# A change to a kernel

A Trainium2 kernel in raw Bass. Each change is traced through the code before it is run; then its result is given, and at the end why.

## The inputs

The reference program's inputs, by name, type and shape:

~~~text
x: float32 [16, 256, 128]
ctx_1024: float32 [16, 1601, 128]
fside_BxSxS2_0: float32 [16, 256, 1601]
mask_BxSxS2_ik1: int32 [16, 256, 1601]
L0_attn_W_qkv: float32 [384, 128]
L0_attn_b_qkv: float32 [384]
L0_attn_W_out: float32 [128, 128]
L0_attn_b_out: float32 [128]
L0_attn_weight_q: float32 [16, 3, 8]
L0_attn_weight_v: float32 [16, 3, 8]
L0_xattn_wq_k: float32 [128, 128]
L0_xattn_wq_b: float32 [128]
L0_xattn_wk_k: float32 [128, 128]
L0_xattn_wk_b: float32 [128]
L0_xattn_wv_k: float32 [128, 128]
L0_xattn_wv_b: float32 [128]
L0_xattn_wo_k: float32 [128, 128]
L0_xattn_wo_b: float32 [128]
L0_ffn_router_W: float32 [128, 15]
L0_ffn_router_b: float32 [15]
L0_ffn_sW1: float32 [128, 128]
L0_ffn_sb1: float32 [128]
L0_ffn_sW2: float32 [128, 128]
L0_ffn_sb2: float32 [128]
L0_ffn_eW1: float32 [15, 128, 128]
L0_ffn_eb1: float32 [15, 128]
L0_ffn_eW2: float32 [15, 128, 128]
L0_ffn_eb2: float32 [15, 128]
~~~

## The kernel

This version passes the check below. Parts that the changes do not touch are left out, as marked.

~~~python
from contextlib import ExitStack
import concourse.bass as bass
from concourse import mybir
F32 = mybir.dt.float32
BF16 = mybir.dt.bfloat16
I32 = mybir.dt.int32
ALU = mybir.AluOpType
ACT = mybir.ActivationFunctionType
AX_X = mybir.AxisListType.X
P = 128
EPS = 1e-5
TT = 4
# ... lines 13 to 21 left out
    def sb(self, name, shape, dt=F32):
        return self.stack.enter_context(self.nc.sbuf_tensor(f"{self.name}_{name}", shape, dt))
    def ps(self, name, shape, dt=F32):
        return self.stack.enter_context(self.nc.psum_tensor(f"{self.name}_{name}", shape, dt))
    def sem(self, name):
        return self.stack.enter_context(self.nc.semaphore(f"{self.name}_{name}"))
def pass_wait(eng, passed):
    eng.sem_inc(passed, 1)
def row_bcast(vec, n=P):
    return vec.rearrange("(a m) -> a m", a=1).to_broadcast([n, vec.shape[0]])
def column(vec):
    return vec.rearrange("(m a) -> m a", a=1)
def make_identity(pool, ident, zeroed, made):
    pool.memset(ident[:, :], 0.0).then_inc(zeroed, 1)
    pool.wait_ge(zeroed, 1)
    pool.affine_select(out=ident[:, :], in_=ident[:, :], compare_op=ALU.not_equal, fill=1.0,
                       base=0, pattern=[[-1, P]], channel_multiplier=1).then_inc(made, 1)
def wavelet_pass(nc, x, W_qkv, b_qkv, W_out, b_out, weight_q, weight_v, x1_dram):
    B, L, D = x.shape
    H, M, Dh = weight_q.shape
    chunks = B * L // CH
# ... lines 43 to 45 left out
    with Scope(nc, "wav") as s:
        ident = s.sb("ident", [P, P])
# ... lines 48 to 78 left out
        x1 = [s.sb(f"x1{u}", [P, TT, P]) for u in range(2)]
# ... lines 80 to 85 left out
        zeroed, ident_made, eps_set = s.sem("zeroed"), s.sem("ident_made"), s.sem("eps_set")
# ... lines 87 to 102 left out
        for k, w in enumerate((weight_q, weight_v)):
            loads.append((wqv_rows[:, k, :].rearrange("m (h d) -> m h d", h=H), w.rearrange("h m d -> m h d")))
# ... lines 105 to 114 left out
        def _(pool):
            make_identity(pool, ident, zeroed, ident_made)
            pool.memset(eps[:, :], EPS).then_inc(eps_set, 1)
            pool.memset(ones[:, :], 1.0).then_inc(eps_set, 1)
            pool.sem_inc(x1_free, 2)
            with pool.Fori(0, chunks // 2) as i:
                for u in range(2):
                    c = i * 2 + u
                    pool.wait_ge(x1_ready, c + 1)
                    pool.dma_start(x1_t[bass.ds(c, 1)].rearrange("c p t d -> (c p) t d"), x1[u][:, :, :]).then_inc(stored[u], 16)
                    pool.wait_ge(stored[u], i * 16 + 16)
                    pool.sem_inc(x1_free, 1)
        @block.tensor
        def _(pe):
            def turn(c, u):
# ... lines 130 to 132 left out
                for t in range(TT):
                    last = pe.transpose(ps_x[:, t * P:(t + 1) * P], xin[u][:, t, :], ident[:, :])
# ... lines 135 to 138 left out
            for k in range(3):
                pe.transpose(ps_w[:, k * P:(k + 1) * P], w_nat[:, k, :], ident[:, :])
            for k in range(2):
                last = pe.transpose(ps_w[:, 3 * P + k * M:3 * P + (k + 1) * M], wqv_rows[:, k, :], ident[0:M, 0:M])
# ... lines 143 to 151 left out
            def finish(c, u):
                pe.wait_ge(mixed_ready, c + 1)
                for t in range(TT):
# ... lines 155 to 157 left out
                    last = pe.matmul(ps_o[u][:, tile], xT[u][:, tile], ident[:, :], start=False, stop=True)
# ... lines 159 to 171 left out
        def _(act):
            def front(c, u):
# ... lines 174 to 176 left out
                act.activation(xT[u][:, :], ps_x[:, :], ACT.Copy).then_inc(xT_copied, 1)
                act.wait_ge(xT_copied, c + 1)
                act.sem_inc(x_free, 1)
# ... lines 180 to 188 left out
            act.sem_inc(x_free, 2)
# ... lines 190 to 201 left out
        def _(dve):
# ... lines 203 to 207 left out
            dve.tensor_tensor(w_c[:, :], wqv_c[:, 0:M], wqv_c[:, M:2 * M], ALU.mult).then_inc(step, 1)
            dve.wait_ge(step, 1)
            dve.tensor_scalar(coef[:, 0:2], w_c[:, 0:2], S ** 9, None, ALU.mult).then_inc(step, 1)
            dve.tensor_scalar(coef[:, 2:3], w_c[:, 2:3], S ** 6, None, ALU.mult).then_inc(step, 1)
            STEPS = 16
            def wavelet(c, u):
# ... lines 214 to 218 left out
                dve.tensor_tensor(d1[:, :, :], q[:, :, 0::2], q[:, :, 1::2], ALU.subtract).then_inc(step, 1)
                dve.wait_ge(step, at + 1)
                dve.tensor_tensor(a2[:, :, :], a1[:, :, 0::2], a1[:, :, 1::2], ALU.add).then_inc(step, 1)
                dve.tensor_tensor(d2[:, :, :], a1[:, :, 0::2], a1[:, :, 1::2], ALU.subtract).then_inc(step, 1)
                dve.wait_ge(step, at + 3)
                dve.tensor_tensor(a3[:, :, :], a2[:, :, 0::2], a2[:, :, 1::2], ALU.add).then_inc(step, 1)
                dve.tensor_tensor(d3[:, :, :], a2[:, :, 0::2], a2[:, :, 1::2], ALU.subtract).then_inc(step, 1)
                dve.scalar_tensor_tensor(out=p3[:, :], in0=d1[:, 0, :], scalar=S ** 3, in1=d1[:, 1, :],
                                         op0=ALU.mult, op1=ALU.mult).then_inc(step, 1)
                dve.wait_ge(step, at + 4)
                dve.scalar_tensor_tensor(out=p2[:, :], in0=d2[:, 0, :], scalar=coef[:, 2:3], in1=d2[:, 1, :],
                                         op0=ALU.mult, op1=ALU.mult).then_inc(step, 1)
                dve.wait_ge(step, at + 6)
                dve.scalar_tensor_tensor(out=p1[:, :], in0=d3[:, 0, :], scalar=coef[:, 1:2], in1=d3[:, 1, :],
                                         op0=ALU.mult, op1=ALU.mult).then_inc(step, 1)
                dve.scalar_tensor_tensor(out=p0[:, :], in0=a3[:, 0, :], scalar=coef[:, 0:1], in1=a3[:, 1, :],
                                         op0=ALU.mult, op1=ALU.mult).then_inc(step, 1)
                dve.wait_ge(step, at + 10)
                dve.tensor_tensor(r1[:, 0::2], p0[:, :], p1[:, :], ALU.add).then_inc(step, 1)
                dve.tensor_tensor(r1[:, 1::2], p0[:, :], p1[:, :], ALU.subtract).then_inc(step, 1)
                dve.wait_ge(step, at + 12)
                dve.tensor_tensor(r2[:, 0::2], r1[:, :], p2[:, :], ALU.add).then_inc(step, 1)
                dve.tensor_tensor(r2[:, 1::2], r1[:, :], p2[:, :], ALU.subtract).then_inc(step, 1)
                dve.wait_ge(step, at + 14)
                dve.tensor_tensor(mixed[u][:, 0::2], r2[:, :], p3[:, :], ALU.add).then_inc(step, 1)
                dve.tensor_tensor(mixed[u][:, 1::2], r2[:, :], p3[:, :], ALU.subtract).then_inc(step, 1)
                dve.wait_ge(step, at + 16)
                dve.sem_inc(mixed_ready, 1)
            def normalize(c, u):
                dve.wait_ge(o_ready, c + 1)
                for t in range(TT):
                    last = dve.bn_stats(stats[:, t, :], ps_o[u][:, t * P:(t + 1) * P])
                last.then_inc(stats_ready, 1)
                dve.wait_ge(stats_ready, c + 1)
                pass_wait(dve, passed)
                for t in range(TT):
                    last = dve.bn_aggr(mv[:, t, :], stats[:, t, :])
                last.then_inc(var_ready, 1)
                dve.wait_ge(std_ready, c + 1)
                dve.reciprocal(rstd[:, :], std[:, :]).then_inc(rstd_ready, 1)
                dve.wait_ge(rstd_ready, c + 1)
                dve.wait_ge(x1_free, c + 1)
                for t in range(TT):
                    last = dve.tensor_scalar(x1[u][:, t, :], ps_o[u][:, t * P:(t + 1) * P], mv[:, t, 0:1], rstd[:, t:t + 1],
                                             ALU.subtract, ALU.mult)
                last.then_inc(x1_ready, 1)
            wavelet(0, 0)
            with dve.Fori(0, PAIRS) as i:
                for u in range(2):
                    wavelet(i * 2 + (u + 1), 1 - u)
                    normalize(i * 2 + u, u)
            wavelet(chunks - 1, 1)
            normalize(chunks - 2, 0)
            normalize(chunks - 1, 1)
class CrossShapes:
    G, HG, DH, LAG, RING = 4, 4, 8, 3, 4
    MASKED = 72
    TOP = 96
    DVE_TILES = (6, 8, 10, 12)
    FILLS = ((0, 9), (0, 10), (0, 12), (1, 1))
    SWEEPS = ((0, 1), (2, 3), (4, 5), (6, 7), (8, 9), (10, 11), (12,), (13, 14), (15,), (), (), (), ())
def cross_jobs(first, last):
    jobs = {(g, t): [] for g in range(4) for t in range(13)}
    jobs[0, 2].append("f5")
# ... lines 283 to 291 stand in the diff
        for k, slot in enumerate([(0, 11), (0, 12), (1, 0), (1, 1)]):
            jobs[slot].append(f"k{k}")
        for k, slot in enumerate([(1, 12), (2, 4), (2, 12), (3, 3)]):
            jobs[slot].append(f"v{k}")
        jobs[1, 2].append("x1")
        jobs[1, 3].append("q")
        jobs[1, 4].append("count")
        jobs[1, 8].append("total")
        jobs[1, 10].append("row")
        for k in range(5):
            jobs[3, (5, 7, 8, 11, 12)[k]].append(f"f{k}")
    for g in range(4):
        if not (last and g == 3):
            jobs[g, 9].insert(0, "top")
    return jobs
PREPARE = (["ctx0", "ctx1", "ctx2", "ctx3", "x1"] + [f"k{k}" for k in range(4)]
           + ["q", "count", "total", "row"] + [f"v{k}" for k in range(4)] + [f"f{k}" for k in range(5)] + ["top"])
def cross_pass(nc, ctx, gate, mask, wq, bq, wk, bk, wv, bv, wo, bo, x1_dram, y2_dram):
    C = CrossShapes
    B, SK, D = ctx.shape
    SQ = gate.shape[1]
    QT = SQ // P
# ... lines 314 to 317 left out
    G, HG, DH, LAG, RING, MASKED, TOP = C.G, C.HG, C.DH, C.LAG, C.RING, C.MASKED, C.TOP
    H = G * HG
    UNITS = HG * QT * 2
    NEG = -998244352.0
    TWO_ONES = 1.0019378662109375
    SCALE = DH ** -0.5
    VW = H * (DH + 1) + 24
    SLOTS = G * KT
    N_DVE = len(C.DVE_TILES)
    N_POOL = KT - N_DVE
    with Scope(nc, "x") as s:
        ident = s.sb("ident", [P, P])
# ... lines 330 to 336 stand in the diff
        wo_sb = s.sb("wo_sb", [P, G, P])
        b_rows = s.sb("b_rows", [1, 2, P])
        b_perm = s.sb("b_perm", [1, 2, P])
        b_qk = s.sb("b_qk", [P, 2])
        bv_sb = s.sb("bv_sb", [P, P])
        bo_sb = s.sb("bo_sb", [P, P])
        nat = s.sb("nat", [P, QT, SK])
# ... lines 344 to 348 left out
        q_f = s.sb("q_f", [P, SQ])
        q_part = [s.sb(f"q_part{n}", [P, SQ], BF16) for n in range(3)]
        k_aug = s.sb("k_aug", [P, H, PK], BF16)
        q_aug = [s.sb(f"q_aug{u}", [P, H, SQ], BF16) for u in range(2)]
        neg = [s.sb(f"neg{u}", [P, QT, PK], BF16) for u in range(2)]
        gate_T = s.sb("gate_T", [P, KT, SQ])
        values = [s.sb(f"values{u}", [P, KT, VW]) for u in range(2)]
        x1_nat = [s.sb(f"x1_nat{u}", [P, QT, D]) for u in range(2)]
        x1_T = s.sb("x1_T", [P, SQ])
        weights = [s.sb(f"weights{r}", [P, HG, 2 * SQ]) for r in range(RING)]
        swept = [s.sb(f"swept{u}", [P, HALF[0]], BF16) for u in range(2)]
        top2 = s.sb("top2", [P, HG * QT, 2])
        top = s.sb("top", [P, HG * QT])
        top_r = s.sb("top_r", [HG * QT, P])
        top_part = [s.sb(f"top_part{n}", [HG * QT, P], BF16) for n in range(3)]
        seen = s.sb("seen", [P, 2, KT])
        seen_n = s.sb("seen_n", [P, 2])
        whole = s.sb("whole", [P, 2])
        fast = s.sb("fast", [P, 1])
        row_c = s.sb("row_c", [P, 2 * HG, KT])
# ... lines 369 to 376 stand in the diff
        ps_m = [s.ps(f"ps_m{u}", [P, 1024]) for u in range(2)]
        ps_o = s.ps("ps_o", [P, 2 * SQ])
        ps_misc = s.ps("ps_misc", [P, 512])
        w_loaded, zeroed, made, set_dve = s.sem("w_loaded"), s.sem("zeroed"), s.sem("made"), s.sem("set_dve")
        b_turned, b_ready = s.sem("b_turned"), s.sem("b_ready")
# ... lines 382 to 387 left out
        misc_ready, misc_read = s.sem("misc_ready"), s.sem("misc_read")
        s_ready = s.sem("s_ready")
        exp_ready = s.sem("exp_ready")
        gated_dve, gated_pool = s.sem("gated_dve"), s.sem("gated_pool")
        applied = s.sem("applied")
        o_copied = s.sem("o_copied")
# ... lines 394 to 400 stand in the diff
        neg_made, general_made = s.sem("neg_made"), s.sem("general_made")
        seen_ready, fast_ready, row_ready = s.sem("seen_ready"), s.sem("fast_ready"), s.sem("row_ready")
        y2_ready = s.sem("y2_ready")
        passed = s.sem("passed")
        N_SET = 10
        block = s.stack.enter_context(nc.Block())
        x1_t = x1_dram.rearrange("(b t p) d -> b p t d", t=QT, p=P)
        y2_t = y2_dram.rearrange("(b t p) d -> b p t d", t=QT, p=P)
        gate_t = gate.rearrange("b (t p) k -> b p t k", t=QT)
        mask_t = mask.rearrange("b (t p) k -> b p t k", t=QT)
# ... lines 411 to 415 left out
        def job_numbers(jobs, b, is_first):
            base = len(PREPARE) if is_first else (b - 1) * n_inner + (len(PREPARE) + n_first)
            number, k = {}, 0
            for slot, names in jobs.items():
                for place in range(len(names)):
                    number[slot, place] = base + k
                    k += 1
            return number, base + k
        def cycles(eng, prologue, cycle, epilogue):
            prologue()
            cycle(0, 0, first_jobs, True, False)
            with eng.Fori(0, (B - 2) // 2) as i:
                for v in range(2):
                    cycle(i * 2 + (1 + v), (1 + v) % 2, inner_jobs, False, False)
            cycle(B - 1, (B - 1) % 2, last_jobs, False, True)
            epilogue()
        def walk(jobs, b, is_first):
            number, _ = job_numbers(jobs, b, is_first)
            for g in range(G):
                for t in range(KT):
                    yield g, t, b * SLOTS + (g * KT + t), [(number[(g, t), k], j) for k, j in enumerate(jobs[g, t])]
        END_JOB = len(PREPARE) + n_first + (B - 2) * n_inner + sum(len(v) for v in last_jobs.values())
        @block.sync
        def _(sp):
# ... lines 440 to 444 left out
            sp.wait_ge(made, 6)
            for j in range(HG):
                sp.dma_start(wo_sb[32 * j:32 * j + DH, :, :],
                             wo.rearrange("(g j d) n -> j d g n", g=G, j=HG)[j]).then_inc(w_loaded, 16)
            def place_k_part(g, n):
                for c in (3 * n, 3 * n + 1, 3 * n + 2):
                    sp.dma_start(k_aug[DH * c:DH * c + DH, HG * g:HG * g + HG, :], k_part[n][32 * g:32 * g + 32, :])\
                      .then_inc(k_loaded[g], 16)
            def place_row(g):
                sp.dma_start(k_aug[MASKED:MASKED + 1, HG * g:HG * g + HG, :], row_bf[:, :]).then_inc(k_loaded[g], 16)
            def place_q_part(u, n):
                for c in (n, n + 3, n + 6):
                    sp.dma_start(q_aug[u][DH * c:DH * c + DH, :, :], q_part[n][:, :]).then_inc(q_loaded[u], 16)
            def place_k(b, g):
                if not (isinstance(b, int) and b == 0):
                    sp.wait_ge(s_ready, (b - 1) * (2 * SLOTS) + 2 * KT * (g + 1))
                    pass_wait(sp, passed)
                sp.wait_ge(part_made[2], b + 1)
                for n in range(3):
                    place_k_part(g, n)
                place_row(g)
# ... lines 466 to 469 left out
            def place_top(b, g, u):
                sp.wait_ge(top_split, b * G + (g + 1))
                for n in range(3):
                    sp.dma_start(q_aug[u][TOP + n:TOP + n + 1, HG * g:HG * g + HG, :], top_part[n][:, :])\
                      .then_inc(top_loaded[g % 2], 16)
            def prologue():
                sp.wait_ge(made, 8)
# ... lines 477 to 482 left out
                place_k(0, 1)
                place_k(0, 2)
                place_top(0, 0, 0)
            def cycle(b, u, jobs, is_first, is_last):
                place_k(b, 3)
                place_top(b, 1, u)
                place_top(b, 2, u)
# ... lines 490 to 511 stand in the diff
            pool.tensor_copy(ident_bf[:, :], ident[:, :]).then_inc(made, 1)
            pool.memset(wo_sb[:, :, :], 0.0).then_inc(made, 1)
            pool.wait_ge(made, 6)
            pool.memset(k_aug[64:TOP, :, :].bitcast(F32), 0.0).then_inc(made, 1)
            pool.wait_ge(made, 7)
            pool.memset(k_aug[TOP:P, :, :].bitcast(F32), TWO_ONES).then_inc(made, 1)
            def remainder(b, n):
                pool.wait_ge(part_made[n], b + 1)
                pool.tensor_tensor(q_f[:, :], q_f[:, :], q_part[n][:, :], ALU.subtract)
                pool.tensor_tensor(k_f, k_f, k_part[n][:, :], ALU.subtract).then_inc(rest_made[n], 1)
            def prologue():
                pool.wait_ge(made, 8)
                remainder(0, 0)
                remainder(0, 1)
            def cycle(b, u, jobs, is_first, is_last):
                for g, t, n, _ in walk(jobs, b, is_first):
                    if t not in C.DVE_TILES:
                        pool.wait_ge(exp_ready, n * 2 + 4)
                        w = weights[(g * KT + t) % RING]
                        pool.tensor_tensor(w[:, :, 0:SQ], w[:, :, SQ:],
                                           gate_T[:, t, :].unsqueeze(1).to_broadcast([P, HG, SQ]), ALU.mult)\
# ... lines 533 to 539 left out
        def _(act):
# ... lines 541 to 543 left out
                act.dma_start(nat[:, :, :], one(gate_t, b)).then_inc(gate_loaded, 16)
            def load_ctx(b):
                c = ctx[b] if isinstance(b, int) else ctx[bass.ds(b, 1)].rearrange("b k d -> (b k) d")
                act.dma_start(ctx_nat[:, 0:KT - 1, :], c[0:(KT - 1) * P, :].rearrange("(t p) d -> p t d", p=P))\
                   .then_inc(ctx_loaded, 16)
                act.dma_start(ctx_nat[0:REST, KT - 1, :], c[(KT - 1) * P:SK, :]).then_inc(ctx_loaded, 16)
# ... lines 550 to 556 stand in the diff
                if name[0] == "f" and k < 6:
                    act.activation(gate_T[:, 2 * k:2 * k + 2, :].rearrange("p t q -> p (t q)"), ps_misc[:, :],
                                   ACT.Copy).then_inc(misc_read, 1)
                elif name == "f6":
                    act.activation(gate_T[0:REST, KT - 1, :], ps_misc[0:REST, 0:SQ], ACT.Copy).then_inc(misc_read, 1)
# ... lines 562 to 569 stand in the diff
                    n = PK // 4
                    act.activation(k_f[:, n * k:n * k + n], ps_misc[:, 0:n], ACT.Identity, bias=b_qk[:, 1:2])\
                       .then_inc(misc_read, 1)
                elif name == "q":
                    act.activation(q_f[:, :], ps_misc[:, 0:SQ], ACT.Identity, bias=b_qk[:, 0:1], scale=SCALE)\
                       .then_inc(misc_read, 1)
                elif name == "row":
                    act.activation(row_bf[:, :], ps_misc[0:HG * KT, 0:P], ACT.Copy).then_inc(misc_read, 1)
            def part(b, n, half, copied=0, u=0):
                lo, hi = half * PK // 2, (half + 1) * PK // 2
                if half:
                    act.activation(k_part[n][:, lo:hi], k_f[:, lo:hi], ACT.Copy).then_inc(part_made[n], 1)
# ... lines 582 to 584 left out
                else:
                    act.wait_ge(misc_read, copied)
# ... lines 587 to 590 left out
                act.activation(q_part[n][:, :], q_f[:, :], ACT.Copy)
                act.activation(k_part[n][:, lo:hi], k_f[:, lo:hi], ACT.Copy)
            def fill(b, u, piece):
                t, lo, hi = piece // 2, piece % 2 * HALF[0], SK if piece % 2 else HALF[0]
                act.wait_ge(mask_loaded, b * 16 + 16)
                act.activation(neg[u][:, t, lo:hi], nat_int[:, t, lo:hi], ACT.Copy, scale=-NEG, bias=NEG).then_inc(neg_made, 1)
            def next_gate(b):
                act.wait_ge(neg_made, b * (2 * QT) + 2 * QT)
                load_gate(b)
            def copy_sums(c, n):
                act.wait_ge(applied, n + (1 - LAG + RING))
                act.wait_ge(o_normed, c)
                act.activation(o_sb[:, :], ps_o[:, :], ACT.Copy).then_inc(o_copied, 1)
# ... lines 604 to 606 left out
            def prologue():
                act.sem_inc(exp_ready, 2)
                act.sem_inc(o_copied, 1)
# ... lines 610 to 612 left out
                for J, name in enumerate(PREPARE):
                    if name == "k0":
                        act.wait_ge(b_ready, 2)
                    if mine(name):
                        copy_job(J, name)
                    if name == "q":
                        part(0, 0, 0, J + 1)
                        part(0, 0, 1)
                        for piece in range(2 * QT):
                            fill(0, 0, piece)
# ... lines 623 to 625 left out
                    if name == "row":
                        for half in range(2):
                            part(0, 2, half)
            def cycle(b, u, jobs, is_first, is_last):
                for g, t, n, todo in walk(jobs, b, is_first):
# ... lines 631 to 637 left out
                    for pair in range(2):
                        act.wait_ge(s_ready, n * 2 + (pair + 1))
                        act.activation(w[:, 2 * pair:2 * pair + 2, SQ:], ps_s[pair][:, :].rearrange("p (h q) -> p h q", h=2),
                                       ACT.Exp).then_inc(exp_ready, 1)
                    for J, name in todo:
# ... lines 643 to 650 left out
                        if mine(name):
                            copy_job(J, name)
# ... lines 653 to 663 left out
                    if (g, t) in C.FILLS:
                        fill(b + 1, 1 - u, C.FILLS.index((g, t)))
                    if (g, t) == (1, 2):
                        next_gate(b + 1)
                    if (g, t) == (1, 4):
                        part(b + 1, 0, 1)
                    if (g, t) in ((1, 6), (1, 7)):
                        part(b + 1, 1, t - 6)
                    if (g, t) in ((1, 10), (1, 11)):
# ... lines 673 to 679 stand in the diff
        @block.vector
        def _(dve):
            def unit(b, g, u, k):
                h, qt, half = k // (2 * QT), k // 2 % QT, k % 2
                m = b * (G * UNITS) + (g * UNITS + k)
                lo, n = half * HALF[0], HALF[half]
                if k == 0:
                    dve.wait_ge(neg_made, b * (2 * QT) + 2 * QT)
                dve.wait_ge(m_ready, m + 1)
                pass_wait(dve, passed)
                dve.tensor_tensor_reduce(out=swept[k % 2][:, 0:n], in0=ps_m[k % 2][:, 0:n], in1=neg[u][:, qt, lo:lo + n],
                                         scale=1.0, scalar=-3.0e38, op0=ALU.add, op1=ALU.max,
                                         accum_out=top2[:, h * QT + qt, half:half + 1]).then_inc(m_read, 1)
            def join(b, g):
                dve.wait_ge(m_read, b * (G * UNITS) + ((g + 1) * UNITS + 2))
                dve.tensor_tensor(top[:, :], top2[:, :, 0], top2[:, :, 1], ALU.max).then_inc(top_ready, 1)
            def split(J, b, g):
                x = ps_misc[0:HG * QT, 0:P]
# ... lines 698 to 709 stand in the diff
                dve.tensor_scalar(seen[:, 0, :], ps_misc[:, 0:KT], 0.0, None, ALU.is_equal)
                dve.tensor_scalar(seen[:, 1, :], ps_misc[:, 0:KT], SQ * NEG, None, ALU.is_le).then_inc(misc_read, 1)
                dve.wait_ge(misc_read, J + 1)
                dve.tensor_reduce(seen_n[:, :], seen[:, :, :], AX_X, ALU.add).then_inc(seen_ready, 1)
            def total(J, b, u):
                dve.wait_ge(misc_ready, J + 1)
                dve.tensor_reduce(whole[:, 0:1], ps_misc[:, 0:2], AX_X, ALU.add)
                dve.tensor_scalar(whole[:, 1:2], ps_misc[:, 0:1], 1.0, None, ALU.is_ge).then_inc(misc_read, 1)
                dve.wait_ge(misc_read, J + 1)
                dve.scalar_tensor_tensor(out=fast[:, :], in0=whole[:, 0:1], scalar=float(PK), in1=whole[:, 1:2],
                                         op0=ALU.is_ge, op1=ALU.mult).then_inc(fast_ready, 1)
                dve.wait_ge(fast_ready, b + 1)
                dve.tensor_scalar(row_c[:, :, :], seen[:, 1, :].unsqueeze(1).to_broadcast([P, 2 * HG, KT]), fast[:, 0:1], NEG, ALU.mult, ALU.mult).then_inc(row_ready, 1)
                dve.tensor_scalar(general[u][:, :], fast[:, :], -1.0, 1.0, ALU.mult, ALU.add).then_inc(general_made, 1)
            def add_bias(J, k, u):
                n = 4 if k < KT // 4 else KT % 4
                dve.wait_ge(misc_ready, J + 1)
                dve.tensor_tensor(values[u][:, 4 * k:4 * k + n, 0:H * (DH + 1)].rearrange("p t (h e) -> p t h e", h=H)[:, :, :, 0:DH],
# ... lines 728 to 738 stand in the diff
                dve.tensor_tensor(y2[:, :, :], ps_misc[:, 0:QT * D].rearrange("p (t d) -> p t d", t=QT),
                                  bo_sb[:, :].unsqueeze(1).to_broadcast([P, QT, D]), ALU.add).then_inc(misc_read, 1)
                dve.wait_ge(misc_read, J + 1)
                dve.tensor_tensor(y2[:, :, :], y2[:, :, :], x1_nat[u][:, :, :], ALU.add).then_inc(y2_ready, 1)
            def prologue():
                dve.wait_ge(w_loaded, 16 * (7 + HG))
                for dst, src in ((b_perm, b_rows), (w_sb, w_nat)):
                    dve.tensor_copy(dst[:, 0, :].rearrange("p (d h) -> p h d", d=DH),
                                    src[:, 0, :].rearrange("p (h d) -> p h d", d=DH)).then_inc(set_dve, 1)
                    dve.tensor_copy(dst[:, 1, :].rearrange("p (g d a) -> p g a d", g=G, d=DH),
                                    src[:, 1, :].rearrange("p (g a d) -> p g a d", g=G, a=HG)).then_inc(set_dve, 1)
# ... lines 750 to 752 left out
                dve.tensor_scalar(b_qk[:, 0:1], ps_o[:, 0:1], SCALE, None, ALU.mult).then_inc(b_ready, 1)
# ... lines 754 to 759 left out
                dve.sem_inc(m_read, 2)
# ... lines 761 to 773 left out
            def cycle(b, u, jobs, is_first, is_last):
                for g, t, n, todo in walk(jobs, b, is_first):
# ... lines 776 to 781 left out
                    if t in C.DVE_TILES:
                        dve.wait_ge(exp_ready, n * 2 + 4)
                        w = weights[(g * KT + t) % RING]
                        dve.tensor_tensor(w[:, :, 0:SQ], w[:, :, SQ:],
                                          gate_T[:, t, :].unsqueeze(1).to_broadcast([P, HG, SQ]), ALU.mult)\
                           .then_inc(gated_dve, 1)
                    for J, name in todo:
                        if name[0] == "v":
                            add_bias(J, int(name[1]), 1 - u)
                        if name == "count":
                            count(J, b + 1)
                        if name == "total":
                            total(J, b + 1, 1 - u)
# ... lines 795 to 806 stand in the diff
            def unit(b, g, u, k):
                h, qt, half = HG * g + k // (2 * QT), k // 2 % QT, k % 2
                m = b * (G * UNITS) + (g * UNITS + k)
                lo, n = half * HALF[0], HALF[half]
                if k == 0:
# ... lines 812 to 814 left out
                for x in (0, 512):
                    last = pe.matmul(ps_m[k % 2][:, x:min(x + 512, n)], q_aug[u][0:TOP, h, qt * P:(qt + 1) * P],
                                     k_aug[0:TOP, h, lo + x:lo + min(x + 512, n)], start=True, stop=True)
                last.then_inc(m_ready, 1)
            def scores(b, g, t, n, u, general_way):
# ... lines 820 to 822 left out
                for pair in range(2):
                    pe.wait_ge(exp_ready, n * 2 + (pair + 1))
                    for j in range(2):
                        h = HG * g + 2 * pair + j
                        dst = ps_s[pair][:, j * SQ:(j + 1) * SQ]
# ... lines 828 to 831 left out
                        for qt in range(QT):
                            pe.matmul(dst[:, qt * P:(qt + 1) * P], neg[u][:, qt, tile], ident_bf[:, :], start=False, stop=False)
                        last = pe.matmul(dst, k_aug[TOP:TOP + 3, h, tile], q_aug[u][TOP:TOP + 3, h, :], start=False, stop=True)
                    last.then_inc(s_ready, 1)
            def apply(c, g, t, n, u):
# ... lines 837 to 844 left out
                for j in range(HG):
                    h = HG * g + j
                    last = pe.matmul(ps_o[32 * j:32 * j + 32, :], values[u][:, t, (DH + 1) * h:(DH + 1) * h + 32],
                                     weights[(g * KT + t) % RING][:, j, :], start=(t == 0), stop=(t == KT - 1))
                last.then_inc(applied, 1)
            def job(J, name, b, u, c=None):
# ... lines 851 to 855 left out
                if name == "x1":
                    pe.wait_ge(x1_loaded[u], b * 8 + (16 - 8 * u))
                if name == "count":
                    pe.wait_ge(neg_made, b * (2 * QT) + 2 * QT)
                if name == "total":
                    pe.wait_ge(seen_ready, b + 1)
                if name == "row":
# ... lines 863 to 865 left out
                if name[:3] == "den":
                    pe.wait_ge(o_copied, c + 2)
                if name == "out":
                    pe.wait_ge(o_normed, c + 1)
                pe.wait_ge(misc_read, J)
                if name[0] == "f":
                    for j in range(2 if k < 6 else 1):
                        for qt in range(QT):
                            w = P if k < 6 else REST
                            at = (QT * j + qt) * P
                            last = pe.transpose(ps_misc[0:w, at:at + P], nat[:, qt, (2 * k + j) * P:(2 * k + j) * P + w], ident[:, :])
                elif name[:3] == "ctx":
                    for j in range(4 if k < 3 else 1):
                        w = P if k < 3 else REST
                        last = pe.transpose(ps_misc[:, j * P:j * P + w], ctx_nat[0:w, 4 * k + j, :], ident[0:w, 0:w])
                elif name == "x1":
                    for qt in range(QT):
                        last = pe.transpose(ps_misc[:, qt * P:(qt + 1) * P], x1_nat[u][:, qt, :], ident[:, :])
                elif name[0] == "k":
                    n = PK // 4
                    last = pe.matmul(ps_misc[:, 0:n], w_sb[:, 1, :], ctx_T[:, n * k:n * k + n], start=True, stop=True)
                elif name == "q":
                    last = pe.matmul(ps_misc[:, 0:SQ], w_sb[:, 0, :], x1_T[:, :], start=True, stop=True)
                elif name[0] == "v":
                    for j in range(4 if k < KT // 4 else KT % 4):
                        last = pe.matmul(ps_misc[:, j * P:(j + 1) * P], ctx_T[:, (4 * k + j) * P:(4 * k + j + 1) * P], wv_sb[:, :],
                                         start=True, stop=True)
                elif name == "count":
                    for t in range(KT):
                        for qt in range(QT):
                            last = pe.matmul(ps_misc[:, t:t + 1], neg[u][:, qt, t * P:(t + 1) * P], ones_bf[:, :],
                                             start=(qt == 0), stop=(qt == QT - 1))
                elif name == "total":
                    last = pe.matmul(ps_misc[:, 0:2], ones[:, :], seen_n[:, :], start=True, stop=True)
                elif name == "row":
                    last = pe.transpose(ps_misc[0:2 * HG * KT, 0:P], row_c[:, :, :].rearrange("p h t -> p (h t)"), ident[:, :])
# ... lines 902 to 908 stand in the diff
                            last = pe.matmul(ps_misc[:, qt * D:(qt + 1) * D], o_T[:, g, qt * P:(qt + 1) * P], wo_sb[:, g, :],
                                             start=(g == 0), stop=(g == G - 1))
                last.then_inc(misc_ready, 1)
            def prologue():
                pe.sem_inc(applied, RING)
                pe.wait_ge(made, 5)
                for J, name in enumerate(PREPARE):
                    if name == "x1":
                        pe.wait_ge(w_loaded, 16 * (7 + HG))
# ... lines 918 to 923 left out
                    if name == "f0":
                        pe.wait_ge(made, 8)
# ... lines 926 to 930 left out
                    job(J, name, 0, 0, 0)
            def outline(b, u, jobs, is_first, is_last, general_way):
                for g, t, n, todo in walk(jobs, b, is_first):
                    ahead = (b, g + 1, u) if g < G - 1 else (b + 1, 0, 1 - u)
                    scores(b, g, t, n, u, general_way)
                    if not (is_last and g == G - 1):
                        for k in C.SWEEPS[t][0:1]:
                            unit(*ahead, k)
                    for J, name in todo:
                        if name in ("f5", "f6"):
# ... lines 941 to 947 stand in the diff
                        else:
                            job(J, name, b + 1, 1 - u)
                    if not (is_last and g == G - 1):
                        for k in C.SWEEPS[t][1:]:
                            unit(*ahead, k)
# ... lines 953 to 955 left out
                    elif not is_first:
                        apply(b * G - 1, G - 1, KT + back, n - LAG, 1 - u)
            def cycle(b, u, jobs, is_first, is_last):
# ... lines 959 to 961 left out
                with pe.If_eq(pe.to_reg(any_mask), 0):
                    outline(b, u, jobs, is_first, is_last, False)
                with pe.Else():
                    outline(b, u, jobs, is_first, is_last, True)
            def epilogue():
# ... lines 967 to 973 stand in the diff
    K = 3
    chunks = y2_dram.shape[0] // CH
    JOBS = E + 1
    y2_t = y2_dram.rearrange("(c t p) d -> c p t d", t=TT, p=P)
    out_t = out.rearrange("b l d -> (b l) d").rearrange("(c t p) d -> c p t d", t=TT, p=P)
    with Scope(nc, "moe") as s:
        ident = s.sb("ident", [P, P])
# ... lines 981 to 1023 left out
        zeroed, ident_made, set_up = s.sem("zeroed"), s.sem("ident_made"), s.sem("set_up")
# ... lines 1025 to 1056 left out
        def _(pool):
            make_identity(pool, ident, zeroed, ident_made)
# ... lines 1059 to 1061 left out
            pool.affine_select(out=earlier[:, :, :], in_=earlier[:, :, :], compare_op=ALU.is_gt, fill=0.0,
                               base=0, pattern=[[1, E], [-1, E]], channel_multiplier=0).then_inc(set_up, 1)
            pool.sem_inc(res_free, 2)
            with pool.Fori(0, chunks // 2) as i:
                for u in range(2):
# ... lines 1067 to 1070 left out
                    pool.sem_inc(res_free, 1)
        @block.tensor
        def _(pe):
# ... lines 1074 to 1086 left out
            def turn_x2(c, u):
                pe.wait_ge(x2_ready, c + 1)
                for t in range(TT):
                    last = pe.transpose(ps_x[:, t * P:(t + 1) * P], x2[:, t, :], ident[:, :])
# ... lines 1091 to 1097 left out
            def turn_cw(c, u):
                pe.wait_ge(cw_ready, c + 1)
                for t in range(TT):
                    last = pe.transpose(ps_x[0:E, t * P:(t + 1) * P], cw[u][:, t, :], ident[:, :])
                last.then_inc(cwT_ready, 1)
            def chunk(c, u, prepare):
                for e in range(JOBS):
                    if e + 1 < JOBS:
                        hidden(c * JOBS + (e + 1), e + 1, u)
                    elif prepare:
# ... lines 1108 to 1119 left out
            pe.transpose(ps_x[:, 0:JOBS], b1_rows[:, :], ident[0:JOBS, 0:JOBS]).then_inc(b1_ready, 1)
# ... lines 1121 to 1131 left out
        def _(act):
# ... lines 1133 to 1139 left out
            def copy_x2T(c, u):
                act.wait_ge(x2T_ready, c + 1)
                act.activation(x2T[u][:, :], ps_x[:, :], ACT.Copy).then_inc(x2T_copied, 1)
# ... lines 1143 to 1145 left out
            def copy_cwT(c, u):
                act.wait_ge(cwT_ready, c + 1)
                act.activation(cwT[u][:, :], ps_x[0:E, :], ACT.Copy).then_inc(cwT_copied, 1)
# ... lines 1149 to 1168 left out
            act.sem_inc(h_copied, 2)
            act.sem_inc(o_ready, 2)
# ... lines 1171 to 1173 left out
            act.activation(b1[:, :], ps_x[:, 0:JOBS], ACT.Copy).then_inc(b1_copied, 1)
# ... lines 1175 to 1184 left out
        def _(dve):
            PREP = 11
            def over(ap, n):
                return ap.unsqueeze(2).to_broadcast([P, TT, n])
            def variance(c, u, base):
# ... lines 1190 to 1193 left out
                dve.wait_ge(step, base + 1)
# ... lines 1195 to 1198 left out
            def normalize(c, u, base):
                dve.wait_ge(std_ready, c + 1)
                dve.reciprocal(rstd[:, :], std[:, :]).then_inc(step, 1)
                dve.wait_ge(step, base + 2)
                for t in range(TT):
                    last = dve.tensor_scalar(x2[:, t, :], yin[u][:, t, :], mv[:, t, 0:1], rstd[:, t:t + 1],
                                             ALU.subtract, ALU.mult)
                last.then_inc(x2_ready, 1)
                dve.wait_ge(x2_ready, c + 1)
                dve.tensor_tensor(acc[u][:, :, :], x2[:, :, :], b2_shared[:, :].unsqueeze(1).to_broadcast([P, TT, D]),
                                  ALU.add).then_inc(step, 1)
                dve.sem_inc(yin_free, 1)
            def shift(c, base):
                dve.wait_ge(router_ready, c + 1)
                dve.tensor_tensor(logit[:, :, :], ps_r[:, 0:TT * E].rearrange("p (t e) -> p t e", t=TT),
                                  b_router[:, :].unsqueeze(1).to_broadcast([P, TT, E]), ALU.add).then_inc(step, 1)
                dve.wait_ge(step, base + 4)
                dve.tensor_reduce(peak[:, :], logit[:, :, :], AX_X, ALU.max).then_inc(step, 1)
                dve.wait_ge(step, base + 5)
                dve.tensor_tensor(shifted[:, :, :], logit[:, :, :], over(peak[:, :], E), ALU.subtract).then_inc(shifted_ready, 1)
            def weigh(c, u, base, stage):
                other = prob[:, :, :].unsqueeze(2).to_broadcast([P, TT, E, E])
                own = prob[:, :, :].unsqueeze(3).to_broadcast([P, TT, E, E])
                if stage == 0:
                    dve.wait_ge(exp_ready, c + 1)
                    dve.tensor_reduce(total[:, :], expd[:, :, :], AX_X, ALU.add).then_inc(step, 1)
                    dve.wait_ge(step, base + 6)
                    dve.reciprocal(inv_total[:, :], total[:, :]).then_inc(step, 1)
                    dve.wait_ge(step, base + 7)
                    dve.tensor_tensor(prob[:, :, :], expd[:, :, :], over(inv_total[:, :], E), ALU.mult).then_inc(step, 1)
                if stage == 1:
                    dve.wait_ge(step, base + 8)
# ... lines 1231 to 1233 left out
                if stage == 3:
                    dve.wait_ge(step, base + 9)
                    for t in range(TT):
                        last = dve.tensor_tensor(tied[:, t, :, :], tied[:, t, :, :], earlier[:, :, :], ALU.mult)
                    last.then_inc(step, 1)
                if stage == 4:
                    dve.wait_ge(step, base + 11)
                    dve.tensor_tensor(above[:, :, :, :], above[:, :, :, :], tied[:, :, :, :], ALU.add).then_inc(above_ready, 1)
                if stage == 5:
# ... lines 1243 to 1245 left out
                    dve.scalar_tensor_tensor(out=cw[u][:, :, :], in0=rank[:, :, :], scalar=float(K), in1=prob[:, :, :],
                                             op0=ALU.is_lt, op1=ALU.mult).then_inc(cw_ready, 1)
# ... lines 1248 to 1257 left out
            def normalize_sum(c, u):
                dve.wait_ge(std2_ready, c + 1)
                dve.reciprocal(rstd2[:, :], std2[:, :]).then_inc(fin_step, 1)
# ... lines 1261 to 1298 left out
            dve.sem_inc(yin_free, 2)
            dve.sem_inc(o_read, 2)
# ... lines 1301 to 1318 left out
def decoder_layer(nc, a, out, scratch_kind="Internal"):
    B, L, D = a["x"].shape
# ... lines 1321 to 1342 left out
~~~

## The check

Each version is built for the chip and then run in the instruction-level simulator with its race detector on. The run must end, and the outputs must be finite and agree with the reference within bounds. A version can fail by a data race, a semaphore race, a deadlock, NaN or inf, wrong values, a read of memory that it has not written, or a refusal by the build. The simulator fills memory that was never written with NaN and refuses most reads of bytes that still belong to an earlier tile.

## Change 1, to the kernel above

~~~diff
--- before.py
+++ after.py
@@ -283,9 +283,11 @@
     jobs[0, 3].append("f6")
     if not first:
         jobs[0, 5].append("den3")
+        jobs[0, 6].append("inv3")
         jobs[0, 7].append("out")
     for g in range(3):
-        jobs[g + 1, 10 if g else 5].append(f"den{g}")
+        jobs[g + 1, 9 if g else 5].append(f"den{g}")
+        jobs[g + 1, 10 if g else 6].append(f"inv{g}")
     if not last:
         for k, slot in enumerate([(0, 4), (0, 6), (0, 8), (0, 10)]):
             jobs[slot].append(f"ctx{k}")
@@ -330,7 +332,7 @@
         ident_bf = s.sb("ident_bf", [P, P], BF16)
         ones = s.sb("ones", [P, P])
         ones_bf = s.sb("ones_bf", [P, 1], BF16)
-        spread = s.sb("spread", [P, P])
+        pick = s.sb("pick", [P, HG])
         w_nat = s.sb("w_nat", [P, 2, P])
         w_sb = s.sb("w_sb", [P, 2, P])
         wv_sb = s.sb("wv_sb", [P, P])
@@ -369,8 +371,7 @@
         row_bf = s.sb("row_bf", [HG * KT, P], BF16)
         general = [s.sb(f"general{u}", [P, 1], I32) for u in range(2)]
         o_sb = s.sb("o_sb", [P, 2 * SQ])
-        total_sb = s.sb("total_sb", [P, SQ])
-        inv = s.sb("inv", [P, SQ])
+        inv = s.sb("inv", [P, QT, HG])
         o_T = s.sb("o_T", [P, G, SQ])
         y2 = s.sb("y2", [P, QT, D])
         ps_s = [s.ps(f"ps_s{u}", [P, 2 * SQ]) for u in range(2)]
@@ -394,7 +395,6 @@
         o_normed = s.sem("o_normed")
         m_ready = s.sem("m_ready")
         m_read = s.sem("m_read")
-        inv_ready = s.sem("inv_ready")
         top_ready, top_step, top_split = s.sem("top_ready"), s.sem("top_step"), s.sem("top_split")
         part_made = [s.sem(f"part_made{n}") for n in range(3)]
         rest_made = [s.sem(f"rest_made{n}") for n in range(2)]
@@ -490,22 +490,21 @@
                 if not is_last:
                     place_q(b + 1, 1 - u)
                     place_k(b + 1, 0)
-                    place_k(b + 1, 1)
                 place_top(b, 3, u)
                 if not is_last:
+                    place_k(b + 1, 1)
                     place_k(b + 1, 2)
                     place_top(b + 1, 0, 1 - u)
             cycles(sp, prologue, cycle, lambda: None)
         @block.gpsimd
         def _(pool):
             pool.memset(ident[:, :], 0.0).then_inc(zeroed, 1)
-            pool.memset(spread[:, :], 0.0).then_inc(zeroed, 1)
+            pool.memset(pick[:, :], 0.0).then_inc(zeroed, 1)
             pool.wait_ge(zeroed, 2)
             pool.affine_select(out=ident[:, :], in_=ident[:, :], compare_op=ALU.not_equal, fill=1.0,
                                base=0, pattern=[[-1, P]], channel_multiplier=1).then_inc(made, 1)
-            by_head = spread[:, :].rearrange("p (j m) -> p j m", j=HG)
-            pool.affine_select(out=by_head, in_=by_head, compare_op=ALU.not_equal, fill=1.0,
-                               base=-DH, pattern=[[-32, HG], [0, 32]], channel_multiplier=1).then_inc(made, 1)
+            pool.affine_select(out=pick[:, :], in_=pick[:, :], compare_op=ALU.not_equal, fill=1.0,
+                               base=-DH, pattern=[[-32, HG]], channel_multiplier=1).then_inc(made, 1)
             pool.memset(ones[:, :], 1.0).then_inc(made, 1)
             pool.memset(ones_bf[:, :], 1.0).then_inc(made, 1)
             pool.wait_ge(made, 1)
@@ -550,7 +549,7 @@
             def load_x1(b, u):
                 act.dma_start(x1_nat[u][:, :, :], one(x1_t, b)).then_inc(x1_loaded[u], 16)
             def mine(name):
-                return name[0] in "fk" or name in ("x1", "q", "row") or name[:3] in ("ctx", "den")
+                return name[0] in "fk" or name in ("x1", "q", "row") or name[:3] == "ctx"
             def copy_job(J, name):
                 k = int(name[-1]) if name[-1].isdigit() else 0
                 act.wait_ge(misc_ready, J + 1)
@@ -562,8 +561,6 @@
                 elif name[:3] == "ctx":
                     n = 4 * P if k < 3 else REST
                     act.activation(ctx_T[:, 4 * P * k:4 * P * k + n], ps_misc[:, 0:n], ACT.Copy).then_inc(misc_read, 1)
-                elif name[:3] == "den":
-                    act.activation(total_sb[:, :], ps_misc[:, 0:SQ], ACT.Copy).then_inc(misc_read, 1)
                 elif name == "x1":
                     act.activation(x1_T[:, :], ps_misc[:, 0:SQ], ACT.Copy).then_inc(misc_read, 1)
                 elif name[0] == "k":
@@ -673,7 +670,6 @@
                         part(b + 1, 2, t - 10)
             def epilogue():
                 copy_sums(B * G - 1, B * SLOTS - 1 + LAG)
-                copy_job(END_JOB, "den3")
                 store(B - 1)
                 act.wait_ge(y2_stored, 16 * B)
             cycles(act, prologue, cycle, epilogue)
@@ -698,12 +694,12 @@
                 c = b * G + g
                 dve.wait_ge(misc_ready, J + 1)
                 dve.tensor_scalar(top_part[0][:, :], x, -1.0, None, ALU.mult).then_inc(top_step, 1)
-                dve.wait_ge(top_step, c * 2 + 1)
+                dve.wait_ge(top_step, c + 1)
+                dve.scalar_tensor_tensor(out=top_part[1][:, :], in0=x, scalar=-1.0, in1=top_part[0][:, :],
+                                         op0=ALU.mult, op1=ALU.subtract)
                 dve.scalar_tensor_tensor(out=top_r[:, :], in0=x, scalar=-1.0, in1=top_part[0][:, :],
                                          op0=ALU.mult, op1=ALU.subtract).then_inc(misc_read, 1)
                 dve.wait_ge(misc_read, J + 1)
-                dve.tensor_copy(top_part[1][:, :], top_r[:, :]).then_inc(top_step, 1)
-                dve.wait_ge(top_step, c * 2 + 2)
                 dve.tensor_tensor(top_part[2][:, :], top_r[:, :], top_part[1][:, :], ALU.subtract).then_inc(top_split, 1)
             def count(J, b):
                 dve.wait_ge(misc_ready, J + 1)
@@ -728,11 +724,14 @@
                                   ps_misc[:, 0:n * P].rearrange("p (t h d) -> p t h d", t=n, h=H),
                                   bv_sb[:, :].rearrange("p (h d) -> p h d", h=H).unsqueeze(1).to_broadcast([P, n, H, DH]),
                                   ALU.add).then_inc(misc_read, 1)
+            def invert(J, c):
+                dve.wait_ge(misc_ready, J + 1)
+                dve.reciprocal(inv[:, :, :], ps_misc[:, 0:QT * HG].rearrange("p (t j) -> p t j", t=QT)).then_inc(misc_read, 1)
             def normalize(J, c, g):
+                dve.wait_ge(misc_ready, J + 1)
+                dve.tensor_tensor(o_T[:, g, :], o_sb[:, 0:SQ], ps_misc[:, 0:SQ], ALU.mult).then_inc(misc_read, 1)
                 dve.wait_ge(misc_read, J + 1)
-                dve.reciprocal(inv[:, :], total_sb[:, :]).then_inc(inv_ready, 1)
-                dve.wait_ge(inv_ready, c + 1)
-                dve.tensor_tensor(o_T[:, g, :], o_sb[:, 0:SQ], inv[:, :], ALU.mult).then_inc(o_normed, 1)
+                dve.sem_inc(o_normed, 1)
             def residual(J, b, u):
                 dve.wait_ge(misc_ready, J + 1)
                 dve.wait_ge(y2_stored, b * 16)
@@ -795,12 +794,15 @@
                         if name == "top":
                             split(J, *ahead[:2])
                         if name[:3] == "den":
+                            invert(J, b * G + (g - 1))
+                        if name[:3] == "inv":
                             normalize(J, b * G + (g - 1), int(name[3]))
                         if name == "out":
                             residual(J, b - 1, 1 - u)
             def epilogue():
-                normalize(END_JOB, B * G - 1, G - 1)
-                residual(END_JOB + 1, B - 1, (B - 1) % 2)
+                invert(END_JOB, B * G - 1)
+                normalize(END_JOB + 1, B * G - 1, G - 1)
+                residual(END_JOB + 2, B - 1, (B - 1) % 2)
             cycles(dve, prologue, cycle, epilogue)
         @block.tensor
         def _(pe):
@@ -902,7 +904,14 @@
                 elif name == "top":
                     last = pe.transpose(ps_misc[0:HG * QT, 0:P], top[:, :], ident[:, :])
                 elif name[:3] == "den":
-                    last = pe.matmul(ps_misc[:, 0:SQ], spread[:, :], o_sb[:, SQ:], start=True, stop=True)
+                    for qt in range(QT):
+                        last = pe.matmul(ps_misc[:, qt * HG:(qt + 1) * HG], o_sb[:, SQ + qt * P:SQ + (qt + 1) * P],
+                                         pick[:, :], start=True, stop=True)
+                elif name[:3] == "inv":
+                    for qt in range(QT):
+                        for j in range(HG):
+                            last = pe.matmul(ps_misc[32 * j:32 * j + 32, qt * P:(qt + 1) * P],
+                                             inv[:, qt, j:j + 1].to_broadcast([P, 32]), ident[:, :], start=True, stop=True)
                 elif name == "out":
                     for qt in range(QT):
                         for g in range(G):
@@ -941,7 +950,7 @@
                             job(J, name, b, u)
                         elif name == "top":
                             job(J, name, None, None, b * G + (g + 1))
-                        elif name[:3] == "den":
+                        elif name[:3] in ("den", "inv"):
                             job(J, name, None, None, b * G + (g - 1))
                         elif name == "out":
                             job(J, name, None, None, b * G - 1)
@@ -967,7 +976,8 @@
                 for back in range(LAG):
                     apply(B * G - 1, G - 1, KT - LAG + back, B * SLOTS - LAG + back, (B - 1) % 2)
                 job(END_JOB, "den3", None, None, B * G - 1)
-                job(END_JOB + 1, "out", None, None, B * G - 1)
+                job(END_JOB + 1, "inv3", None, None, B * G - 1)
+                job(END_JOB + 2, "out", None, None, B * G - 1)
             cycles(pe, prologue, cycle, epilogue)
 def experts_pass(nc, y2_dram, router_W, router_b, sW1, sb1, sW2, sb2, eW1, eb1, eW2, eb2, out):
     E, D, H = eW1.shape
~~~

### Trace

1. Hunks in order.
- Job table: `inv3` is added at (0,6). `den1`/`den2` move from slot 10 to 9, and `inv0` goes to (1,6), `inv1` to (2,10), `inv2` to (3,10).
- `spread` [P,P] becomes `pick` [P,HG]. `total_sb` is removed and `inv` shrinks to [P,QT,HG].
- Semaphore `inv_ready` is removed.
- SP: `place_k(b + 1, 1)` moves behind `place_top(b, 3, u)`.
- Pool: memset and affine_select now act on `pick`.
- ACT: `den` leaves `mine` and `copy_job`, and the epilogue copy goes.
- DVE split: one `top_step` increment per call; `top_part[1]` is computed from PSUM.
- DVE: new `invert`; `normalize` reads `ps_misc`; `o_normed` rises by `sem_inc`. Dispatch and epilogue are extended.
- PE: new `den` and `inv` matmuls into `ps_misc`, dispatch, and epilogue jobs END_JOB to +2.

2. Job numbers. `walk` and `job_numbers` use one dict, so every engine sees the same J. At (0,6) the list is `inv3`, then `ctx1` (the `if not first` append runs first). At (2,9) `jobs[g, 9].insert(0, "top")` gives `top`, `den1`. In the last batch (3,9) holds only `den2`. END_JOB sums the `last_jobs` lengths; `n_first` and `n_inner` are computed in left-out lines. DVE epilogue numbers END_JOB, +1, +2 match PE's `den3`, `inv3`, `out`. ACT owns none of the three, and `"inv0"[0]` is not in "fk", so `mine` is false. Each job thus has exactly one reader that increments `misc_read`.

3. Is `pick` right? The value is p - 8 - 32j, and fill 1.0 applies where it is zero: rows 8, 40, 72, 104. The value block is 9 wide per head and the slice starts at (DH+1)*h, so row 8 of each 32-row strip holds the sum. The old `spread` picked the same rows. The memset comes before `pool.wait_ge(zeroed, 2)`, and PE waits `made` 5 in its prologue. The number of `made` increments stays the same.

4. `den` shapes. Stationary `o_sb[:, SQ+qt*P: +P]` is [128,128], moving `pick` is [128,4], and the output is [128 queries, 4] at columns 4qt. With QT = 2 (two tiles of SQ fill 512 columns in `f`), the output is 8 columns. `start=True` clears bits and not data, as the Trainium skill's PSUM page says, so the second group's clear leaves the first four columns intact; neither group accumulates afterwards. The reciprocal reads `ps_misc[:, 0:8]` as (t j), matching `inv[:, t, j]`.

5. `inv` matmul. Stationary `inv[:, qt, j:j+1]` is broadcast to [128,32] and moving is the identity, giving out[m,q] = inv[q,qt,j] on partitions 32j to 32j+31, columns qt*128. Four strips times two halves write all of [128,256]. Output start partitions 0/32/64/96 are legal column tiles, and `apply` uses the same form. Operands are fp32 in SBUF, the output fp32 in PSUM, within one bank. `normalize` then multiplies `o_sb[:, 0:SQ]` by this: one SBUF and one PSUM input, which is legal.

6. Is `inv` written before PE reads it, and not overwritten early? `invert` increments `misc_read` on the reciprocal; PE's `inv` job waits `misc_read` >= J, which includes it. The next `invert` waits `misc_ready` of a later job, after the previous `inv` matmuls. Both directions close.

7. `o_sb` and `o_normed`. PE `den` waits `o_copied` c+2 (one preset by ACT). `copy_sums(c, n)` waits `applied` n+(1-LAG+RING), and the epilogue's n = B*SLOTS-1+LAG places it at t=2 of the following group, so slot 9 would be late enough; its cycle call is left out, but the wait guards the read. DVE's read of `o_sb` follows through `misc_ready`. Overwriting waits `o_normed` >= c. That is now raised by `dve.sem_inc` only after `dve.wait_ge(misc_read, J + 1)`, so the multiply has completed; a bare sequencer increment would not show that, but the wait before it does. PE's `out` waits the same count c+1.

8. `o_T`. `out` at (0,7) reads all four groups; group 3 is written at (0,6). The next write is group 0 at (1,6), after `misc_ready` of `out`. For b=0, `den0` comes at (1,5) with c=0. In the epilogue `out` waits `o_normed` B*G, reached by the normalize at END_JOB+1. No stale use.

9. Could the engines lock? At (0,5) PE does unit 10, `den3`, unit 11, then slot 6: scores, unit 12, `inv3`, `ctx1`. DVE needs units 10 and 11, then `invert`; neither waits for `inv3`. At slot 6 the DVE gate waits `exp_ready` n*2+4, which ACT raises before its todo list. DVE then normalizes, PE runs `ctx1`, ACT copies it. The same walk fits (1,5)/(1,6). At (2,9) there are no sweeps: `top`, split, `den1`, `invert`; at (2,10) DVE gates first, then takes `inv1`. The exact placement of DVE's units is in left-out lines, but slot 6 has only unit 12, which PE issues before the job, and slots 9 and 10 have none. No cycle is visible.

10. Split. `top_step` gets one increment per c and the wait is c+1: c=0 meets 1, c=4 meets 5. `top_part[0]` is complete before both later reads. The first scalar_tensor_tensor writes `top_part[1]` without an increment; the second one increments `misc_read`, and the wait J+1 follows. Does that cover the first? The Trainium skill calls the DVE queue strict FIFO and has a held-back next op wait for pipeline drain; it also states that one intervening op removes the stale read, and here an op plus a wait separate the pair. `top_r` is directly covered. bf16 output of an fp32 result rounds as the old copy did. PE's next `ps_misc` write follows the second reader, issued last.

11. Are `top_part` buffers still being read by DMA? Printed `split` has no wait for that, before or after. The order must run through PE's wait on `top_loaded` ahead of group scores, in left-out lines 820 to 822. `top_part[0]` was written first already, so moving `top_part[1]` slightly earlier stays behind the same `misc_ready`.

12. SP order. `place_top(b,3)` waits `top_split` b*4+4, made at (2,9). That split needs group-3 units of batch b, not K of b+1. `place_k(b+1,1)` waits scores of (b,1), long finished. Its first user is the sweep for group 1 at (b+1,0), while `place_k(b+1,2)` and the top of b+1 follow as before. `k_part` and `row_bf` are next rewritten in cycle b+1 from (1,3) on; the guarding ACT waits are not shown, but they count on completed loads rather than SP order. Each `k_loaded[g]` has its own semaphore, so the swap does not mix counts.

13. Removed waits: `inv_ready` and ACT's den copy go together with `total_sb`; no printed line still names them or `spread`. SBUF use shrinks.

14. Weighing. Shapes, numbering, ordering and progress agree. The riskiest new access is PE reading `inv` as a broadcast stationary operand just after DVE writes it; `pe.wait_ge(misc_read, J)` closes it. Residual risk lies in the unincremented `top_part[1]` write and in unseen DVE unit placement. The forecast is a pass.

Verdict before the run: it passes the check (chance of passing: 84 in 100).

### Result

The version passed the check. It also gave the right result on a Trainium2 chip.

## Why change 1 passed

A near version deadlocked:

~~~text
DeadlockException: Deadlock detected!
simulate(): machine quiescent with 50 timeline(s) still parked — deadlock:
  core 0 I-1023: parked on SemWait { wait: SyncWait { sync_type: semaphore, id: 149, ant_name: Some("x_exp_ready"), wait_mode: sem_ge_imm, wait_value: Some(10), wait_reg: None }, receive_overhead_ns: 35 }
  core 0 I-1855: parked on SemWait { wait: SyncWait { sync_type: semaphore, id: 146, ant_name: Some("x_misc_ready"), wait_mode: sem_ge_imm, wait_value: Some(24), wait_reg: None }, receive_overhead_ns: 8 }
[cut]
~~~

From that version to this one:

~~~diff
--- before.py
+++ after.py
@@ -695,12 +695,11 @@
                 dve.wait_ge(misc_ready, J + 1)
                 dve.tensor_scalar(top_part[0][:, :], x, -1.0, None, ALU.mult).then_inc(top_step, 1)
-                dve.wait_ge(top_step, c * 2 + 1)
+                dve.wait_ge(top_step, c + 1)
                 dve.scalar_tensor_tensor(out=top_part[1][:, :], in0=x, scalar=-1.0, in1=top_part[0][:, :],
                                          op0=ALU.mult, op1=ALU.subtract)
                 dve.scalar_tensor_tensor(out=top_r[:, :], in0=x, scalar=-1.0, in1=top_part[0][:, :],
-                                         op0=ALU.mult, op1=ALU.subtract).then_inc(top_step, 1)
-                dve.wait_ge(top_step, c * 2 + 2)
-                dve.scalar_tensor_tensor(out=top_part[2][:, :], in0=top_r[:, :], scalar=1.0, in1=top_part[1][:, :],
-                                         op0=ALU.mult, op1=ALU.subtract).then_inc(top_split, 1)
+                                         op0=ALU.mult, op1=ALU.subtract).then_inc(misc_read, 1)
+                dve.wait_ge(misc_read, J + 1)
+                dve.tensor_tensor(top_part[2][:, :], top_r[:, :], top_part[1][:, :], ALU.subtract).then_inc(top_split, 1)
             def count(J, b):
                 dve.wait_ge(misc_ready, J + 1)
~~~

The exposed place is the slot hand-over of `ps_misc`. PE opens every job with `pe.wait_ge(misc_read, J)`, so each job's reader must raise `misc_read` exactly once. That rule comes from the code. In `split`, the increment now sits on the scalar_tensor_tensor that writes `top_r`, the last read of `x`, followed by `dve.wait_ge(misc_read, J + 1)`. The new `invert` and `normalize` raise it once each too.

The near version put `.then_inc(top_step, 1)` on that instruction and raised `misc_read` nowhere in `split`. `PREPARE` has 23 jobs, so its `top` is J = 22. Without its increment the count stops at 22, while PE needs 23 before the next job, `f5` at (0,2). The message shows `x_misc_ready` awaited at 24, which is J + 1 for J = 23: likely ACT's `copy_job` for `f5`. ACT has then raised `exp_ready` to 2 + 6 = 8, so the waiter for 10 is likely Pool's gate at n = 3 (3 * 2 + 4). The cut message does not name PE's own wait.

The unincremented `top_part[1]` write is followed by another DVE op and a wait before its reader; the VectorE page says that one intervening DVE op removes the stale read. The wait is on the count that the later op raises, not on one raised by the write itself. The given results, in the simulator and on the chip, agree.

The trace in hindsight. The forecast was right. Step 2 ("exactly one reader that increments `misc_read`"), step 6 (`misc_read` >= J) and step 10 ("the second one increments `misc_read`") together decide the case. The trace never said that losing the `top` increment would stop PE at the next job, and step 14 ranked the read of `inv` as riskiest instead. Step 9 rested on left-out lines for where DVE places its units. Steps 11 and 12 rested on left-out lines for the guards of `top_part`, `k_part` and `row_bf`. The pass shows that no fault arose there in the tested run, without showing those lines. It also answers the doubt about the `top_part[1]` write for that run.

To carry over. When a reader of a shared PSUM slot is rewritten, check that its last read still raises the release semaphore exactly once per job, and follow the writer's next wait with the real job number.
